# A change to a kernel

A Trainium2 kernel in raw Bass. Each change is traced through the code before it is run; then its result is given, and at the end why.

## The inputs

From the reference program:

~~~python
kernel_name = 'mk_prb_d1_jaxref_r4_495c89'
~~~

The reference program's inputs, by name, type and shape:

~~~text
L0_attn_x: float32 [4, 1024, 512]
L0_attn_log_decay: float32 [16]
L0_attn_Wq: float32 [512, 512]
L0_attn_Wk: float32 [512, 512]
L0_attn_Wv: float32 [512, 512]
L0_attn_Wo: float32 [512, 512]
L0_attn_Wg1: float32 [512, 32]
L0_attn_Wg2: float32 [32, 512]
L0_attn_norm_w: float32 [512]
L0_ffn_Wg: float32 [512, 8]
L0_ffn_w1: float32 [8, 512, 2048]
L0_ffn_w2: float32 [8, 2048, 512]
~~~

## The kernel

This version passes the check below. Parts that the changes do not touch are left out, as marked.

~~~python
from contextlib import ExitStack
import concourse.bass as bass
import numpy as np
from concourse import mybir
F32 = mybir.dt.float32
F32R = mybir.dt.float32r
BF16 = mybir.dt.bfloat16
I32 = mybir.dt.int32
U32 = mybir.dt.uint32
ALU = mybir.AluOpType
ACT = mybir.ActivationFunctionType
AX = mybir.AxisListType
P = 128
BATCH, SEQ, D = 4, 1024, 512
TOKENS = BATCH * SEQ
TILES = TOKENS // P
CHUNKS = SEQ // P
DT = D // P
HEADS, HD = 16, 32
HPG = P // HD
GROUPS = HEADS // HPG
TPG = 4
GT = TPG * P
SUPERS = TILES // TPG
ATTN_UNITS = SUPERS * GROUPS
WSET = ("q", "k", "v", "o")
EPS = 1e-5
EXPERTS, TOP, FF = 8, 2, 2048
# ... lines 29 to 31 left out
FPC = 4
FCHUNKS = FT // FPC
# ... lines 34 to 45 left out
UNITS = 8
UNITS_PER_EXPERT = 2 * FT
WEIGHT_UNITS = 4 * DT
def build(nc, x, log_decay, wq, wk, wv, wo, wg1, wg2, norm_w, w_route, w1, w2, out):
# ... lines 50 to 58 left out
    with ExitStack() as ctx:
# ... lines 60 to 78 left out
        for n in "vqk":
            w_hi[n], w_lo[n] = (asb(f"w{n}_{part}", [P, DT, D], F32R) for part in ("hi", "lo"))
# ... lines 81 to 84 left out
        LOG_HI, LOG_LO = slice(2 * HD, 2 * HD + EXPERTS), slice(2 * HD + EXPERTS, 2 * (HD + EXPERTS))
        LOG_BOTH = slice(LOG_HI.start, LOG_LO.stop)
        logitsT = asb("logitsT", [LOG_BOTH.stop, GT])
        g2_parts = asb("wg2_parts", [P, D], F32R)
        g1T_parts = asb("g1T_parts", [P, GT], F32R)
# ... lines 90 to 97 left out
        before = asb("before", [P, P], BF16)
# ... lines 99 to 116 left out
        tanh_g = asb("tanh_g", [P, GT])
# ... lines 118 to 140 left out
        w_hi["o"], w_lo["o"] = (asb(f"wo_{part}", [P, DT, D], F32R) for part in ("hi", "lo"))
        loading = ExitStack()
        attn_raw = sb("attn_raw", [P, UNITS, D], F32, loading)
# ... lines 144 to 160 left out
        def ffn_chunk(c):
            for name, parts in (("w1_hi", w1_hi), ("w1_lo", w1_lo), ("w2_hi", w2_hi), ("w2_lo", w2_lo)):
                parts[c] = esb(f"{name}{c}", [P, FPC, D], F32R)
# ... lines 164 to 169 left out
            ffn_chunk(c)
        h_hi = [esb(f"h_hi{i}", [P, max(BLOCKS) * P], F32R) for i in range(2)]
        h_lo = [esb(f"h_lo{i}", [P, max(BLOCKS) * P], F32R) for i in range(2)]
        raw = esb("raw_weights", [P, UNITS, D])
        y = esb("y", [P, max(BLOCKS), D])
        x_blocks = esb("x_blocks", [P, D])
        experts_only.close()
# ... lines 177 to 183 stand in the diff
        names = """decays_loaded decay_cols_made small_loaded norm_col_halved consts_made tables_made tables_masked decay_made carry_zero diff_ready
            xn_ready xn_turned xnT_hi_made xnT_lo_made var_ready rstd_ready
            q_projected k_projected v_projected small_projected gate_projected
            q_ready k_ready v_ready g1_hi_made g1_lo_made tanh_ready
            qd_ready kdT_ready kd_turned kd_ready scored masked updated states_ready attended
            gated_ready gated_turned squared mean_sq_ready head_scale_ready normed_ready
            oT_hi_made oT_lo_made out_projected y_ready
            logits_copied logits_turned logits_read takes_ready counted counts_read slots_ready routed
# ... lines 192 to 198 left out
        S = {n: sem(n) for n in names}
# ... lines 200 to 203 left out
        attn_raw_loaded = [sem(f"attn_raw_loaded{i}") for i in range(UNITS)]
        raw_loaded = [sem(f"raw_loaded{i}") for i in range(UNITS)]
# ... lines 206 to 209 left out
        def wait(eng, *pairs):
            for s, v in pairs:
                if v > 0:
                    eng.wait_ge(S[s] if isinstance(s, str) else s, v)
# ... lines 214 to 216 left out
        def expert_blocks(eng, e, main, spare, skipped, used=None):
            used = used or spares_of(eng, e)
            main(0)
            for i in range(SPARES):
                with eng.If(used[i] > 0):
                    spare(1 + i)
                with eng.Else():
                    for name, count in skipped:
                        eng.sem_inc(S[f"{name}{1 + i}"], count)
# ... lines 226 to 253 left out
        def unit_parts(u):
            c, i = u // 8, u % 8
            hi, lo = (w1_hi, w1_lo) if i < FPC else (w2_hi, w2_lo)
            return hi[c][:, i % FPC, :], lo[c][:, i % FPC, :]
        def unit_source(e, u):
            c, i = u // 8, u % 8
            if i < FPC:
                return w1[e].rearrange("(q t d) f -> t q d f", q=QUADS, t=DT)[i, :, :, c * D:(c + 1) * D]
            first = (c * FPC + i % FPC) * P
            return w2[e, first:first + P, :].rearrange("(q d) n -> q d n", q=QUADS)
        def turned_of(u):
            return (turned_odd if u % 2 else turned_even)[:, :]
        def squares_of(u):
            return squares[:, u % 2, :]
        def turned_xn(t):
# ... lines 269 to 277 stand in the diff
        def carried_chunks(u):
            return TPG if u // GROUPS % 2 == 0 else TPG - 1
        def by_chunk(ap):
            return ap.rearrange("p (c s) -> p c s", c=TPG)
        def token_cols(xT, i):
            return xT[:, :, i * P:(i + 1) * P].rearrange("p t (q c) -> p t q c", q=QUADS)
        def by_k_tile(blocks):
            return blocks[:, :].rearrange("p (q t c) -> p t q c", q=QUADS, t=DT)
        @block.sync
        def _(sp):
# ... lines 288 to 294 left out
            def load_residual(t):
                wait(sp, ("y_ready", t - TPG + 1))
                sp.dma_start(x_res[:, t % TPG, :], x_rows[t * P:(t + 1) * P, :]).then_inc(x_res_loaded[t % TPG], 16)
            def store_y(t):
                sp.wait_ge(S["y_ready"], t + 1)
                sp.dma_start(out[t * P:(t + 1) * P, :], y_attn[:, t % 2, :]).then_inc(y_stored[t % 2], 16)
            def store_last_y(nth, j):
                sp.wait_ge(S["y_ready"], TILES - TPG + nth + 1)
                t = TILES - TPG + j
                sp.dma_start(out[t * P:(t + 1) * P, :], x_res[:, j, :]).then_inc(y_stored[t % 2], 16)
            def load_weights(u):
                if u >= UNITS:
                    wait(sp, ("attn_w_lo", u - UNITS + 1))
                w = (wq, wk, wv, wo)[u // DT]
                sp.dma_start(attn_raw[:, u % UNITS, :], w[u % DT * P:(u % DT + 1) * P, :]).then_inc(attn_raw_loaded[u % UNITS], 16)
# ... lines 310 to 312 left out
            for u in range(UNITS):
# ... lines 314 to 322 left out
            for u in range(UNITS, WEIGHT_UNITS):
# ... lines 324 to 326 left out
            def load_unit(e, u):
                wait(sp, ("ffn_lo", UNITS_PER_EXPERT * e + u - UNITS + 1))
                sp.dma_start(raw[:, u % UNITS, :], unit_source(e, u)).then_inc(raw_loaded[u % UNITS], 16)
            for u in range(ATTN_UNITS):
# ... lines 331 to 336 left out
                if u == ATTN_UNITS - GROUPS:
                    sp.wait_ge(S["xn_turned"], TILES)
                    for s in xn_stored:
                        sp.wait_ge(s, 16 * SUPERS)
                    for n in range(UNITS):
# ... lines 342 to 345 left out
                if i == 1 and g > 0:
                    for j in range(TPG):
                        store_y(TPG * (g - 1) + j)
                    if g < SUPERS - 1:
                        store_xn(TPG * (g + 1) + 2)
                        store_xn(TPG * (g + 1) + 3)
                    if g < SUPERS - 2:
                        load_x(TPG * (g + 2) + 2)
                        load_x(TPG * (g + 2) + 3)
                if i == GROUPS - 1:
                    for j in range(TPG):
                        load_residual(TPG * g + j)
                    if g < SUPERS - 2:
                        store_xn(TPG * (g + 2))
                        store_xn(TPG * (g + 2) + 1)
                    if g < SUPERS - 3:
                        load_x(TPG * (g + 3))
                        load_x(TPG * (g + 3) + 1)
            for n in range(UNITS, 2 * UNITS):
# ... lines 365 to 367 left out
            for e in range(EXPERTS):
                for u in range(UNITS if e else 2 * UNITS, UNITS_PER_EXPERT):
                    load_unit(e, u)
                if e < EXPERTS - 1:
                    for u in range(UNITS):
# ... lines 373 to 382 left out
        def _(pool):
# ... lines 384 to 421 left out
            def decayed_k(u):
                pool.wait_ge(S["k_ready"], u + 1)
# ... lines 424 to 428 left out
            def decayed_q(u):
                pool.wait_ge(S["q_ready"], u + 1)
# ... lines 431 to 434 left out
            def mask_tables(first, behind):
                pool.wait_ge(S["tables_made"], behind)
                g_.affine_select(out=intra_decay[:, first:behind, :], in_=intra_decay[:, first:behind, :],
                                 compare_op=ALU.is_ge, fill=0.0, base=0, pattern=[[0, behind - first], [1, P]],
# ... lines 439 to 452 left out
            for first, slots in parts:
                values = unused[:, first:first + slots.shape[2]]
# ... lines 455 to 460 left out
            def route(g, t, i):
                pool.wait_ge(S["slots_ready"], g + 1)
                pool.wait_ge(S["table_init"], 16 * (1 + SPARES))
                pool.indirect_dma_start(table[:, :], bass.IndirectOffsetOnAxis(ap=slot_no[:, t, i:i + 1], axis=0),
                                        record[:, t, i, :], None, bounds_check=EXPERTS * CAP - 1,
                                        oob_is_err=False).then_inc(S["routed"], 16)
            ROUTES = [(t, r) for t in range(TPG) for r in range(TOP)]
            def head_scales(u):
                pool.wait_ge(S["mean_sq_ready"], u + 1)
                g_.tensor_tensor(head_scale[:, u % 2, :], mean_sq[:, u % 2, :], minus_half[:, :], ALU.pow).then_inc(S["head_scale_ready"], 1)
            def first_gathers():
                pool.wait_ge(S["first_rows_ready"], 1)
                for s in xn_stored:
                    pool.wait_ge(s, 16 * SUPERS)
                for i in range(BLOCKS[0]):
                    pool.indirect_dma_start(y[:, i, :], None, xn_dram[:, :],
                                            bass.IndirectOffsetOnAxis(ap=first_row[:, i:i + 1], axis=0),
                                            bounds_check=TOKENS - 1, oob_is_err=False).then_inc(first_gathered[i], 16)
            norm_scale(2)
# ... lines 480 to 504 stand in the diff
                    if g < SUPERS - 2:
                        norm_scale(2 * (g + 2))
                if u == ATTN_UNITS - 3:
                    first_gathers()
            def gather(e, j, only=None):
                for i in range(BLOCKS[j]) if only is None else only:
                    nth, col = FIRST[j] + i, COLUMN[j] + i
# ... lines 512 to 532 left out
            head_scales(ATTN_UNITS - 1)
# ... lines 534 to 555 left out
        def _(act):
# ... lines 557 to 559 left out
            for i in range(GROUPS):
                a.activation(k_decay[:, i, :], cols_left[:, :], ACT.Exp, scale=ld_col[:, i:i + 1])
                a.activation(q_decay[:, i, :], cols_past[:, :], ACT.Exp, scale=ld_col[:, i:i + 1])
            a.activation(chunk_decay[:, :], ld_col[:, :], ACT.Exp, scale=float(P)).then_inc(S["decay_made"], 1)
            def decay_tables(heads):
                act.wait_ge(S["diff_ready"], 1)
                for h in heads:
                    a.activation(intra_decay[:, h, :], diff[:, :], ACT.Exp, scale=ld_row[:, h:h + 1]).then_inc(S["tables_made"], 1)
            decay_tables(range(HPG))
            def xnT_high(t):
                j = t % TPG
                act.wait_ge(S["xn_turned"], t + 1)
                wait(act, ("k_projected", GROUPS * (t // TPG)))
                a.copy(xnT_hi[:, :, j * P:(j + 1) * P], turned_xn(t)).then_inc(S["xnT_hi_made"], 1)
            def weights_high(n, ts=range(DT)):
                if n == "o":
                    act.wait_ge(S["norm_col_halved"], 1)
                for t in ts:
                    u = WSET.index(n) * DT + t
                    act.wait_ge(attn_raw_loaded[u % UNITS], 16 * (u // UNITS + 1))
                    scale = norm_col[:, t:t + 1] if n == "o" else 1.0
                    a.activation(w_hi[n][:, t, :], attn_raw[:, u % UNITS, :], ACT.Copy, scale=scale).then_inc(S["attn_w_hi"], 1)
            def silu_q(u):
                act.wait_ge(S["q_projected"], u + 1)
                wait(act, ("qd_ready", u))
                a.activation(qT[:, :], proj[0][:, :], ACT.Silu).then_inc(S["q_ready"], 1)
            def silu_k(u):
                act.wait_ge(S["k_projected"], u + 1)
                wait(act, ("kdT_ready", u))
                a.activation(kT[:, :], proj[1][:, :], ACT.Silu).then_inc(S["k_ready"], 1)
# ... lines 590 to 600 stand in the diff
                    act.wait_ge(S["v_projected"], TILES)
                if e == 0 and u == FPC:
                    act.wait_ge(S["q_projected"], ATTN_UNITS)
                if e == 0 and u == UNITS:
                    act.wait_ge(S["y_ready"], TILES)
                    for s in y_stored:
                        act.wait_ge(s, 16 * TILES // 2)
                a.copy(unit_parts(u)[0], raw[:, u % UNITS, :]).then_inc(S["ffn_hi"], 1)
            def oT_high(u):
# ... lines 610 to 612 left out
                a.copy(oT_hi[:, u % GROUPS, :], normed[:, :]).then_inc(S["oT_hi_made"], 1)
# ... lines 614 to 622 left out
                xnT_high(t)
            weights_high("k")
            act.wait_ge(S["small_loaded"], 16 * 7)
            a.copy(small_parts[:, :, GATE_HI], small_raw[:, :, 0:HD]).then_inc(S["small_hi"], 1)
            a.copy(small_parts[:, :, LOG_HI], small_raw[:, :, HD:]).then_inc(S["small_hi"], 1)
            decay_tables(range(HPG, EARLY_TABLES))
            weights_high("v")
# ... lines 630 to 635 stand in the diff
            for t in range(1, TPG):
                silu_v(t)
            def first_high(i):
                act.wait_ge(S["x_turned"], i + 1)
                a.copy(xT_hi[0][:, :, i * P:(i + 1) * P],
                       first_bank[i][:, :].rearrange("p (t c) -> p t c", t=DT)).then_inc(S["xT_hi_made"], 1)
# ... lines 642 to 668 stand in the diff
                    gate_high(g + 1)
                    for j in range(TPG):
                        silu_v(TPG * (g + 1) + j)
                if u == ATTN_UNITS - GROUPS:
                    for n in range(FPC):
                        split_high(0, n)
            for i in range(3):
                first_high(i)
            oT_high(ATTN_UNITS - 3)
            square(ATTN_UNITS - 1)
            oT_high(ATTN_UNITS - 2)
            first_high(3)
            oT_high(ATTN_UNITS - 1)
            def expert(e, follows):
                def rows_out(j):
                    for i in range(0, BLOCKS[j], 2):
# ... lines 685 to 688 left out
                        a.activation(y[:, i, :], y_bank[i][:, :], ACT.Copy, scale=slot_gate[:, col:col + 1]
                                     ).then_inc(S[f"spare_y_by_act{j}" if 0 < j < LAST else "y_by_act"], 1)
                def main(j):
                    n, turn = BLOCKS[j], turns(j, follows)
                    for f in range(FT):
# ... lines 694 to 698 left out
                        for de, u in split_units(j, f, follows):
                            split_high(e + de, u)
# ... lines 701 to 705 left out
                def spare(j):
                    for c in range(FCHUNKS + 1):
# ... lines 708 to 710 left out
                        if c > 0:
                            wait(act, (f"spare_turned{j}", FCHUNKS * e + c))
                            a.copy(h_hi[(c - 1) % 2][:, :], xt_bank[(c - 1) % 2][:, :]).then_inc(S[f"spare_hi_made{j}"], 1)
# ... lines 714 to 718 left out
        def _(dve):
# ... lines 720 to 725 left out
            def norm_pair(pair):
                j = pair % 2 * 2
                for i in (j, j + 1):
                    dve.wait_ge(x_in_loaded[i], 16 * (pair // 2 + 1))
                    last = v_.bn_stats(stats[:, i, :], x_in[:, i, :])
                step(last)
# ... lines 732 to 740 left out
            def xnT_low(t):
                j = t % TPG
                cols = slice(j * P, (j + 1) * P)
                dve.wait_ge(S["xnT_hi_made"], t + 1)
                v_.tensor_tensor(xnT_lo[:, :, cols], turned_xn(t), xnT_hi[:, :, cols].bitcast(F32), ALU.subtract).then_inc(S["xnT_lo_made"], 1)
            def weights_low(n, ts=range(DT)):
                for t in ts:
# ... lines 748 to 750 left out
                    if n == "o":
                        ins = v_.scalar_tensor_tensor(w_lo[n][:, t, :], attn_raw[:, u % UNITS, :], norm_col[:, t:t + 1], hi,
                                                      ALU.mult, ALU.subtract)
                    else:
                        ins = v_.tensor_tensor(w_lo[n][:, t, :], attn_raw[:, u % UNITS, :], hi, ALU.subtract)
                    ins.then_inc(S["attn_w_lo"], 1)
            def gate_low(g):
                dve.wait_ge(S["g1_hi_made"], g + 1)
                hi = g1T_parts[0:HD, :].bitcast(F32)
                v_.tensor_tensor(g1T_parts[2 * HD:3 * HD, :], small_bank(g)[0:HD, :], hi, ALU.subtract)
                v_.tensor_copy(g1T_parts[3 * HD:, :], small_bank(g)[GATE_LO, :]).then_inc(S["g1_lo_made"], 1)
            def mask(u, rs):
                dve.wait_ge(S["scored"], u + 1)
                dve.wait_ge(S["tables_masked"], min(u + 1, 3))
                for r in rs:
                    v_.tensor_tensor(by_chunk(scores[:, r, :]), by_chunk(sc[r][:, :]),
                                     decay_cols(intra_decay[:, u % GROUPS * HPG + r, :]), ALU.mult).then_inc(S["masked"], 1)
            def mean_square(u):
                dve.wait_ge(S["squared"], u + 1)
                step(v_.tensor_reduce(sum_sq[:, :], squares_of(u).rearrange("p (b e) -> p b e", e=HD), AX.X, ALU.add))
# ... lines 771 to 777 stand in the diff
                dve.wait_ge(S["consts_made"], 12 + TPG * TOP)
                wait(dve, ("routed", 16 * TOP * TPG * g))
                for t in range(TPG):
                    last = v_.max(ranked[:, t, :], logits[:, t, :])
                step(last)
                best = ranked[:, :, 0:1]
                v_.tensor_tensor(record[:, :, :, 2:], logits[:, :, :].unsqueeze(2).to_broadcast([P, TPG, TOP, EXPERTS]),
# ... lines 785 to 787 left out
                for t in range(TPG):
                    last = v_.max_index(rank_no[:, t, :], ranked[:, t, :], logits[:, t, :])
                step(last)
# ... lines 791 to 795 left out
            def read_counts(g):
                dve.wait_ge(S["counted"], g + 1)
                dve.wait_ge(S["carry_zero"], 1)
                counts = o_bank[:, COUNTS].rearrange("p (t e) -> p t e", e=EXPERTS)
# ... lines 800 to 809 left out
            def states(u):
# ... lines 811 to 816 left out
                step(v_.tensor_tensor(update[:, 0:n, :], by_chunk(t_bank[:, :])[:, 0:n, :],
                                      same_head[:, :].unsqueeze(1).to_broadcast([P, n, P]), ALU.mult))
                if g % 2 == 0:
                    step(v_.scalar_tensor_tensor(state[:, 2, :], update[:, 0, :], decay, update[:, 1, :], ALU.mult, ALU.add))
                    step(v_.scalar_tensor_tensor(state[:, 3, :], state[:, 2, :], decay, update[:, 2, :], ALU.mult, ALU.add))
                    last = v_.scalar_tensor_tensor(carry[:, i, :], state[:, 3, :], decay, update[:, 3, :], ALU.mult, ALU.add)
                else:
                    step(v_.scalar_tensor_tensor(state[:, 1, :], carry[:, i, :], decay, update[:, 0, :], ALU.mult, ALU.add))
                    step(v_.scalar_tensor_tensor(state[:, 2, :], state[:, 1, :], decay, update[:, 1, :], ALU.mult, ALU.add))
                    last = v_.scalar_tensor_tensor(state[:, 3, :], state[:, 2, :], decay, update[:, 2, :], ALU.mult, ALU.add)
                last.then_inc(S["states_ready"], 1)
            def gate_output(u):
                dve.wait_ge(S["attended"], u + 1)
                dve.wait_ge(S["tanh_ready"], u + 1)
                v_.scalar_tensor_tensor(gated[:, :], tanh_g[:, :], 1.0, o_bank[:, :], ALU.add, ALU.mult).then_inc(S["gated_ready"], 1)
                dve.wait_ge(S["gated_ready"], u + 1)
# ... lines 833 to 844 left out
            def add_residual(t, bank):
                wait(dve, ("out_projected", t + 1), (x_res_loaded[t % TPG], 16 * (t // TPG + 1)),
                     (y_stored[t % 2], 16 * (t // 2)), ("pads_init", 16))
                v_.tensor_tensor(y_attn[:, t % 2, :], bank[:, :], x_res[:, t % TPG, :], ALU.add).then_inc(S["y_ready"], 1)
            def split_low(e, u):
                dve.wait_ge(S["ffn_hi"], UNITS_PER_EXPERT * e + u + 1)
                hi, lo = unit_parts(u)
                v_.tensor_tensor(lo, raw[:, u % UNITS, :], hi.bitcast(F32), ALU.subtract).then_inc(S["ffn_lo"], 1)
# ... lines 853 to 856 left out
            def first_low(i):
                dve.wait_ge(S["xT_hi_made"], i + 1)
                part = slice(i * P, (i + 1) * P)
                v_.tensor_tensor(xT_lo[0][:, :, part], first_bank[i][:, :].rearrange("p (t c) -> p t c", t=DT),
                                 xT_hi[0][:, :, part].bitcast(F32), ALU.subtract).then_inc(S["xT_lo_made"], 1)
            def gather_rows(e):
                dve.wait_ge(S["rec_loaded"], 32 * (e + 1))
                step(v_.tensor_scalar(gather_base[:, :], slot_rec[:, :, 0], float(TOKENS - 1), float(QUADS), ALU.min, ALU.mult))
                for q in range(QUADS):
                    for i in range(QUADS):
                        last = v_.tensor_scalar(gather_row[q * 32:(q + 1) * 32, :, i], gather_base[i * 32:(i + 1) * 32, :],
                                                float(q), None, ALU.add)
                last.then_inc(S["gather_rows_ready"], 1)
# ... lines 870 to 906 left out
            for i in range(HPG):
                rows = slice(i * HD, (i + 1) * HD)
                hi = g2_hi[rows, :].bitcast(F32)
                if i == 1:
                    ins = v_.tensor_tensor(g2_parts[rows, :], g2_raw[rows, :], hi, ALU.subtract)
                else:
                    ins = v_.tensor_copy(g2_parts[rows, :], hi)
                ins.then_inc(S["small_lo"], 1)
            v_.tensor_scalar(norm_col[:, :], norm_col[:, :], 0.5, None, ALU.mult).then_inc(S["norm_col_halved"], 1)
            gate_low(0)
# ... lines 917 to 923 left out
            for u in range(ATTN_UNITS):
# ... lines 925 to 933 left out
                states(u)
                if u > 1:
                    turn_back(u - 2)
                if i == 2 and g < SUPERS - 1:
                    for j in range(TPG):
                        xnT_low(TPG * (g + 1) + j)
                elif u > 1:
# ... lines 941 to 946 stand in the diff
                if u == ATTN_UNITS - 3:
                    first_rows()
                if i == 1 and g > 0:
                    add_residual(TPG * (g - 1), proj[0])
                    if g < SUPERS - 1:
                        norm_pair(2 * (g + 1) + 1)
                    add_residual(TPG * (g - 1) + 1, proj[1])
                    if g == SUPERS - 1:
                        for n in range(FPC):
                            split_low(0, n)
                    add_residual(TPG * (g - 1) + 2, proj[0])
                    add_residual(TPG * (g - 1) + 3, proj[1])
                    if g < SUPERS - 1:
                        normalise(TPG * (g + 1) + 2)
                        normalise(TPG * (g + 1) + 3)
# ... lines 962 to 968 stand in the diff
                        norm_pair(2 * (g + 2))
                    read_counts(g + 1)
                    give_slots(g + 1)
                    if g == SUPERS - 2:
                        v_.tensor_scalar(spare_used[:, 0, :], taken[0:1, :], float(MAIN), None, ALU.is_gt)
                        v_.tensor_scalar(spare_used[:, 1, :], taken[0:1, :], float(MAIN + P), None, ALU.is_gt).then_inc(S["spare_known"], 1)
                    else:
                        normalise(TPG * (g + 2))
                        normalise(TPG * (g + 2) + 1)
            scale_heads(ATTN_UNITS - 2)
            turn_back(ATTN_UNITS - 2)
            mean_square(ATTN_UNITS - 1)
            oT_low(ATTN_UNITS - 2)
            for i in range(1, BLOCKS[0] - 1):
                first_low(i)
            split_low(0, FPC)
            split_low(0, FPC + 1)
            first_low(BLOCKS[0] - 1)
            scale_heads(ATTN_UNITS - 1)
            turn_back(ATTN_UNITS - 1)
            oT_low(ATTN_UNITS - 1)
            for n in range(FPC + 2, UNITS):
                split_low(0, n)
            def add_last_residuals(js):
                for j in js:
                    wait(dve, ("out_projected", TILES - TPG + j + 1), (x_res_loaded[j], 16 * SUPERS))
                    v_.tensor_tensor(x_res[:, j, :], last_out_bank[j][:, :], x_res[:, j, :], ALU.add).then_inc(S["y_ready"], 1)
# ... lines 996 to 1039 left out
        def _(pe):
            mm = nc.tensor.matmul
            def product(dest, left, right, k_tiles=1, at=lambda ap, t: ap, at_r=None, between=lambda i: None):
# ... lines 1043 to 1046 left out
                for t in range(k_tiles):
                    for l, r in passes:
                        last = mm(dest, at(left[l], t), at_r(right[r], t), start=(i == 0), stop=(i == n - 1))
                        i += 1
                        between(i)
                return last
            def turn(dest, source, tiles):
                for t in range(tiles):
                    last = nc.tensor.transpose(dest[:, t * P:(t + 1) * P], source[:, t * P:(t + 1) * P], ident[:, :])
                return last
            slab = lambda ap, t: ap[:, t, :]
            xnT, oT = (xnT_hi, xnT_lo), (oT_hi, oT_lo)
            def project(n, u, bank, done, between=lambda i: None):
                cols = slice(u % GROUPS * P, (u % GROUPS + 1) * P)
                product(bank[:, :], (w_hi[n], w_lo[n]), xnT, DT, lambda ap, t: ap[:, t, cols], slab,
                        between).then_inc(S[done], 1)
            def project_v(t, between=lambda i: None):
                cols = slice(t % TPG * P, (t % TPG + 1) * P)
                product(v_bank(t)[:, :], xnT, (w_hi["v"], w_lo["v"]), DT, lambda ap, s: ap[:, s, cols], slab,
                        between).then_inc(S["v_projected"], 1)
            def project_small(g):
                for t in range(DT):
                    for part in xnT:
                        last = mm(small_bank(g)[0:LOG_BOTH.stop, :], small_parts[:, t, :], part[:, t, :],
                                  start=(t == 0 and part is xnT_hi), stop=(t == DT - 1 and part is xnT_lo))
                last.then_inc(S["small_projected"], 1)
            def weights_arrive(n):
                first = WSET.index(n) * DT
                pe.wait_ge(S["attn_w_lo"], first + 1)
                return lambda i: wait(pe, ("attn_w_lo", first + i // 3 + 1)) if i % 3 == 0 and i < 3 * DT else None
            def turn_xn(g, bank_free=lambda j: None):
                for j in range(TPG):
                    pe.wait_ge(S["xn_ready"], TPG * g + j + 1)
                    bank_free(j)
                    turn((xn_bank if g else first_xn_bank)[j], xn[:, j, :], DT).then_inc(S["xn_turned"], 1)
            def score(u):
                pe.wait_ge(S["q_ready"], u + 1)
                pe.wait_ge(S["k_ready"], u + 1)
                wait(pe, ("masked", HPG * u))
                if u % GROUPS == GROUPS - 1 and u < ATTN_UNITS - 1:
                    pe.wait_ge(S["xnT_lo_made"], TPG * (u // GROUPS + 1) + 2)
                for c in range(TPG):
                    part = slice(c * P, (c + 1) * P)
                    for r in range(HPG):
                        rows = slice(r * HD, (r + 1) * HD)
                        last = mm(sc[r][:, part], kT[rows, part], qT[rows, part], start=True, stop=True)
# ... lines 1093 to 1102 stand in the diff
                pe.wait_ge(S["takes_ready"], g + 1)
                wait(pe, ("gated_ready", GROUPS * g))
                first = COUNTS.start
                mm(o_bank[:, first:first + TPG * EXPERTS], before[:, :], takes[:, :, :].rearrange("p t e -> p (t e)"),
                   start=True, stop=False, skip_group_check=True)
                for j in range(TPG):
                    part = slice(first + (j + 1) * EXPERTS, first + (TPG + 1) * EXPERTS)
                    last = mm(o_bank[:, part].rearrange("p (t e) -> p t e", e=EXPERTS), ones[:, :],
                              takes[:, j:j + 1, :].to_broadcast([P, TPG - j, EXPERTS]),
                              start=False, stop=(j == TPG - 1), skip_group_check=True)
                last.then_inc(S["counted"], 1)
            def turn_kd(u):
                pe.wait_ge(S["kdT_ready"], u + 1)
                wait(pe, ("states_ready", u))
# ... lines 1117 to 1127 stand in the diff
                        last = mm(t_bank[rows, c * P + r * HD:c * P + (r + 1) * HD], kd[:, c, rows],
                                  v[:, c, i * P + r * HD:i * P + (r + 1) * HD], start=True, stop=True)
                last.then_inc(S["updated"], 1)
            def attend(u):
                g, i = u // GROUPS, u % GROUPS
                pe.wait_ge(S["counts_read"], g + 1)
                pe.wait_ge(S["states_ready"], u + 1)
                pe.wait_ge(S["qd_ready"], u + 1)
                if g % 2 == 0:
                    first = 1
                    before_chunk = [None, update[:, 0, :], state[:, 2, :], state[:, 3, :]]
                else:
                    first = 0
                    before_chunk = [carry[:, i, :], state[:, 1, :], state[:, 2, :], state[:, 3, :]]
                for c in range(first, TPG):
                    part = slice(c * P, (c + 1) * P)
                    mm(o_bank[:, part], before_chunk[c], qdT[:, part], start=(c == first), stop=False, skip_group_check=True)
                pe.wait_ge(S["masked"], HPG * (u + 1))
                for c in range(TPG):
                    part = slice(c * P, (c + 1) * P)
                    for r in range(HPG):
                        rows = slice(r * HD, (r + 1) * HD)
                        last = mm(o_bank[rows, part], v[:, c, i * P + r * HD:i * P + (r + 1) * HD], scores[:, r, part],
                                  start=False, stop=(c == TPG - 1 and r == HPG - 1), skip_group_check=True)
                last.then_inc(S["attended"], 1)
            def project_out(j, bank, ks, start, stop, last_ready=None):
                part = slice(j * P, (j + 1) * P)
                for t in ks:
                    if t == GROUPS - 1 and last_ready:
                        wait(pe, ("oT_lo_made", last_ready))
                    for l, r in ((0, 0), (0, 1), (1, 0)):
                        last = mm(bank[:, :], oT[l][:, t, part], (w_hi["o"], w_lo["o"])[r][:, t, :],
                                  start=(start and t == ks[0] and l == r == 0), stop=(stop and t == ks[-1] and l == 1))
                if stop:
                    last.then_inc(S["out_projected"], 1)
            def turn_first(i):
                pe.wait_ge(first_gathered[i], 16)
                for t in range(DT):
                    for q in range(QUADS):
                        rows, first = slice(q * HD, (q + 1) * HD), q * P + t * HD
                        last = mm(first_bank[i][rows, t * P:(t + 1) * P], y[:, i, first:first + HD], ident[:, :], start=True, stop=True)
                last.then_inc(S["x_turned"], 1)
            pe.wait_ge(S["consts_made"], 6)
            def first_q_high(j):
                cols = slice(j * P, (j + 1) * P)
                pe.wait_ge(S["xnT_hi_made"], j + 1)
                for t in range(DT):
                    pe.wait_ge(S["attn_w_hi"], t + 1)
                    mm(proj[0][:, cols], w_hi["q"][:, t, 0:P], xnT_hi[:, t, cols], start=(j == t == 0), stop=False,
                       skip_group_check=True)
            turn_xn(0, lambda j: first_q_high(j - 2) if j > 1 else None)
            for j in range(TPG - 2, TPG):
                first_q_high(j)
            def project_first(n, bank, done, passes, starts=True):
                first = WSET.index(n) * DT
                for nth, (w_part, x_part, t) in enumerate(passes):
                    pe.wait_ge(S["attn_w_lo" if w_part is w_lo else "attn_w_hi"], first + t + 1)
                    pe.wait_ge(S["xnT_lo_made" if x_part is xnT_lo else "xnT_hi_made"], TPG)
                    last = mm(bank[:, :], w_part[n][:, t, 0:P], x_part[:, t, :], start=(starts and nth == 0),
                              stop=(nth == len(passes) - 1), skip_group_check=not starts)
                last.then_inc(S[done], 1)
# ... lines 1189 to 1191 left out
            project_first("q", proj[0], "q_projected", lo_hi[:2] + hi_lo + lo_hi[2:], False)
            project_first("k", proj[1], "k_projected", hi_hi + hi_lo + lo_hi)
            pe.wait_ge(S["small_lo"], 2)
            project_small(0)
            project_v(0, weights_arrive("v"))
            turn_logits(0)
            project_v(1)
# ... lines 1199 to 1233 stand in the diff
                        if j == 0:
                            pe.wait_ge(S["q_ready"], u + 2)
                            wait(pe, ("oT_lo_made", TPG * g - 1))
                        elif j == 1:
                            pe.wait_ge(S["k_ready"], u + 2)
                        else:
# ... lines 1240 to 1264 stand in the diff
            for i in range(3):
                turn_first(i)
            project_out(2, last_out_bank[2], (0,), True, False)
            attend(u)
            project_out(3, last_out_bank[3], (0,), True, False)
            pe.wait_ge(S["oT_lo_made"], u - 1)
            for j in range(TPG):
# ... lines 1272 to 1277 left out
            pe.wait_ge(S["gated_ready"], u + 1)
            def finish_out():
                pe.wait_ge(S["oT_lo_made"], ATTN_UNITS)
                for j in range(TPG):
                    project_out(j, last_out_bank[j], (GROUPS - 1,), False, True)
            def expert(e, follows):
                def banks_read(j):
                    if e == j == 0:
                        pe.wait_ge(S["y_ready"], TILES - 1)
                    wait(pe, *evicted(e, j))
                def main(j):
                    n = BLOCKS[j]
                    xT = (xT_hi[j], xT_lo[j])
                    def up(f):
                        if j == 0 and f % FPC == 0:
                            pe.wait_ge(S["ffn_lo"], UNITS_PER_EXPERT * e + 8 * (f // FPC) + FPC)
                        c = f // FPC
                        cols = slice(f % FPC * P, (f % FPC + 1) * P)
                        product(h_bank[f % 2][:, 0:n * P], (w1_hi[c], w1_lo[c]), xT, DT,
                                lambda ap, t: ap[:, t, cols], lambda ap, t: ap[:, t, :]).then_inc(S["h_done"], 1)
                    def down_part(f, i):
                        part, c = slice(i * P, (i + 1) * P), f // FPC
                        hi, lo = h_parts(e, j, f)
                        for l, (hx, wx) in enumerate(((hi, w2_hi), (hi, w2_lo), (lo, w2_hi))):
                            last = mm(y_bank[i][:, :], hx[:, part], wx[c][:, f % FPC, :],
                                      start=(f == 0 and l == 0), stop=(f == FT - 1 and l == 2))
                        if f == FT - 1:
                            last.then_inc(S["y_done"], 1)
                    def down(f):
# ... lines 1307 to 1309 left out
                        if j == 0 and f % FPC == 0:
                            pe.wait_ge(S["ffn_lo"], UNITS_PER_EXPERT * e + 8 * (f // FPC + 1))
# ... lines 1312 to 1319 left out
                    for f in range(FT):
# ... lines 1321 to 1325 left out
                        elif f > 0:
# ... lines 1327 to 1331 left out
                def spare(j):
                    pe.wait_ge(S["xT_lo_made"], SLOT_TILES * (e + 1))
                    for c in range(FCHUNKS + 2):
# ... lines 1335 to 1337 left out
                        if 0 < c <= FCHUNKS:
                            wait(pe, (f"spare_h_ready{j}", FCHUNKS * e + c))
                            turn(xt_bank[(c - 1) % 2], xg[:, (c - 1) % 2, :], FPC).then_inc(S[f"spare_turned{j}"], 1)
                        if c > 1:
# ... lines 1342 to 1345 left out
                            for f in range(FPC):
                                part = slice(f * P, (f + 1) * P)
                                for l, (hx, wx) in enumerate(((h_hi, w2_hi), (h_hi, w2_lo), (h_lo, w2_hi))):
                                    last = mm(y_bank[0][:, :], hx[d % 2][:, part], wx[d][:, f, :],
                                              start=(d == f == l == 0), stop=(d == FCHUNKS - 1 and f == FPC - 1 and l == 2))
                    last.then_inc(S[f"spare_y_done{j}"], 1)
# ... lines 1352 to 1370 left out
~~~

## The check

Each version is built for the chip and then run in the instruction-level simulator with its race detector on. The run must end, and the outputs must be finite and agree with the reference within bounds. A version can fail by a data race, a semaphore race, a deadlock, NaN or inf, wrong values, a read of memory that it has not written, or a refusal by the build. The simulator fills memory that was never written with NaN and refuses most reads of bytes that still belong to an earlier tile.

## Change 1, to the kernel above

~~~diff
--- before.py
+++ after.py
@@ -177,7 +177,7 @@
         banks = [ctx.enter_context(nc.psum_tensor(f"bank{i}", [P, D], F32)) for i in range(8)]
         proj, sc, o_bank, t_bank = banks[0:2], banks[2:6], banks[6], banks[7]
         y_bank, xt_bank, h_bank = [banks[0], banks[1], banks[6], banks[7]], banks[2:4], banks[4:6]
-        first_xn_bank, first_small_bank, first_v_bank, xn_bank = sc, sc[0], sc[1:], [sc[0], sc[1], proj[0], proj[1]]
+        first_xn_bank, first_small_bank, first_v_bank, xn_bank = sc, sc[0], sc[1:], [sc[0], sc[1], proj[1], proj[0]]
         last_out_bank, first_bank = [proj[0], proj[1], sc[0], t_bank], [sc[1], sc[2], sc[3], sc[1]]
         LAST_Y = [0, 1, 3, 2]
         LOGITS, COUNTS = slice(0, TPG * 2 * EXPERTS), slice(TPG * 2 * EXPERTS, (3 * TPG + 1) * EXPERTS)
@@ -269,9 +269,11 @@
             bank = (first_xn_bank if t < TPG else xn_bank)[t % TPG]
             return bank[:, :].rearrange("p (t c) -> p t c", t=DT)
         def small_bank(g):
-            return proj[0] if g else first_small_bank
+            return proj[1] if g else first_small_bank
+        def gate_bank(u):
+            return proj[0] if u < ATTN_UNITS - 1 else proj[1]
         def v_bank(t):
-            return first_v_bank[t] if t < TPG - 1 else proj[1 - t % 2]
+            return first_v_bank[t] if t < TPG - 1 else proj[t % 2]
         EARLY_TABLES = 2 * HPG
         def decay_cols(table_row):
             return table_row.unsqueeze(1).to_broadcast([P, TPG, P])
@@ -480,25 +482,22 @@
             norm_scale(3)
             for u in range(ATTN_UNITS):
                 g, i = u // GROUPS, u % GROUPS
-                ahead = 5 if g else 3
                 if i == 0:
                     pool.wait_ge(S["scored"], u + 1)
-                    for t, r in ROUTES[:ahead]:
+                    for t, r in ROUTES[:2]:
                         route(g, t, r)
-                if u > 1 and i > 0:
-                    head_scales(u - 1)
                 if u < ATTN_UNITS - 1:
                     decayed_k(u + 1)
-                    if u > 0 and i == 0:
+                    if i < 2:
+                        for t, r in ROUTES[2 + 3 * i:5 + 3 * i]:
+                            route(g, t, r)
+                    if u > 0:
                         head_scales(u - 1)
                     decayed_q(u + 1)
+                elif u > 0:
+                    head_scales(u - 1)
                 if u == 0:
                     mask_tables(EARLY_TABLES, HEADS)
-                if u == 1:
-                    head_scales(0)
-                if i == 0:
-                    for t, r in ROUTES[ahead:]:
-                        route(g, t, r)
                 if i == 1 and 0 < g < SUPERS - 1:
                     norm_scale(2 * (g + 1) + 1)
                 if i == GROUPS - 1 and g < SUPERS - 1:
@@ -590,11 +589,13 @@
             def silu_v(t):
                 act.wait_ge(S["v_projected"], t + 1)
                 a.activation(v[:, t % TPG, :], v_bank(t)[:, :], ACT.Silu).then_inc(S["v_ready"], 1)
+            def copy_logits(g):
+                act.wait_ge(S["small_projected"], g + 1)
+                a.copy(logitsT[LOG_BOTH, :], small_bank(g)[LOG_BOTH, :]).then_inc(S["logits_copied"], 1)
             def gate_high(g):
                 act.wait_ge(S["small_projected"], g + 1)
                 a.copy(g1T_parts[0:HD, :], small_bank(g)[0:HD, :])
                 a.copy(g1T_parts[HD:2 * HD, :], small_bank(g)[0:HD, :]).then_inc(S["g1_hi_made"], 1)
-                a.copy(logitsT[LOG_BOTH, :], small_bank(g)[LOG_BOTH, :]).then_inc(S["logits_copied"], 1)
             def split_high(e, u):
                 act.wait_ge(raw_loaded[u % UNITS], 16 * (FPC * e + u // UNITS + 1))
                 if e == 0 and u == 0:
@@ -630,6 +631,7 @@
             a.copy(g2_hi[:, :], g2_raw[:, :]).then_inc(S["small_hi"], 1)
             silu_q(0)
             silu_k(0)
+            copy_logits(0)
             gate_high(0)
             silu_v(0)
             weights_high("o")
@@ -642,27 +644,33 @@
             def turned_high(m, j, i):
                 act.wait_ge(S["x_turned"], m + 1)
                 a.copy(token_cols(xT_hi[j], i), by_k_tile(x_blocks)).then_inc(S["xT_hi_made"], 1)
-            for u in range(ATTN_UNITS):
-                g, i = u // GROUPS, u % GROUPS
+            def copy_kd(u):
                 act.wait_ge(S["kd_turned"], u + 1)
                 n = carried_chunks(u)
                 a.copy(kd[:, 0:n, :], by_chunk(t_bank[:, :])[:, 0:n, :]).then_inc(S["kd_ready"], 1)
+            copy_kd(0)
+            for u in range(ATTN_UNITS):
+                g, i = u // GROUPS, u % GROUPS
                 act.wait_ge(S["gate_projected"], u + 1)
                 wait(act, ("gated_ready", u))
-                a.activation(tanh_g[:, :], proj[1][:, :], ACT.Tanh, scale=0.5).then_inc(S["tanh_ready"], 1)
+                a.activation(tanh_g[:, :], gate_bank(u)[:, :], ACT.Tanh, scale=0.5).then_inc(S["tanh_ready"], 1)
                 if u == 0:
                     decay_tables(range(EARLY_TABLES, HEADS))
                 if u > 0:
                     square(u - 1)
                 if u < ATTN_UNITS - 1:
+                    silu_k(u + 1)
                     silu_q(u + 1)
-                    if u == ATTN_UNITS - 2:
-                        for n in range(FPC, UNITS):
-                            split_high(0, n)
-                    silu_k(u + 1)
                 if i == 2 and g < SUPERS - 1:
                     for j in range(TPG):
                         xnT_high(TPG * (g + 1) + j)
+                if i == GROUPS - 1 and g < SUPERS - 1:
+                    copy_logits(g + 1)
+                if u < ATTN_UNITS - 1:
+                    copy_kd(u + 1)
+                if u == ATTN_UNITS - 2:
+                    for n in range(FPC, UNITS):
+                        split_high(0, n)
                 if 1 < u < ATTN_UNITS - 1:
                     oT_high(u - 2)
                 if i == GROUPS - 1 and g < SUPERS - 1:
@@ -771,7 +779,7 @@
                 v_.tensor_scalar(mean_sq[:, u % 2, :], sum_sq[:, :], 1.0 / (4 * HD), EPS, ALU.mult, ALU.add).then_inc(S["mean_sq_ready"], 1)
             def read_logits(g):
                 dve.wait_ge(S["logits_turned"], g + 1)
-                both = o_bank[:, LOGITS].rearrange("p (t part e) -> p t e part", part=2, e=EXPERTS)
+                both = t_bank[:, LOGITS].rearrange("p (t part e) -> p t e part", part=2, e=EXPERTS)
                 v_.tensor_reduce(logits[:, :, :], both, AX.X, ALU.add).then_inc(S["logits_read"], 1)
             def choose(g):
                 dve.wait_ge(S["logits_read"], g + 1)
@@ -941,6 +949,8 @@
                     oT_low(u - 2)
                 if u == ATTN_UNITS - 1:
                     first_low(0)
+                if i == GROUPS - 1 and g < SUPERS - 1:
+                    gate_low(g + 1)
                 gate_output(u)
                 if i == 2 and g < SUPERS - 1:
                     oT_low(u - 2)
@@ -962,7 +972,6 @@
                     else:
                         first_used = spares_of(dve, 0)
                 if i == GROUPS - 1 and g < SUPERS - 1:
-                    gate_low(g + 1)
                     read_logits(g + 1)
                     choose(g + 1)
                     if g < SUPERS - 2:
@@ -1093,10 +1102,11 @@
                 last.then_inc(S["scored"], 1)
             def turn_logits(g):
                 pe.wait_ge(S["logits_copied"], g + 1)
-                wait(pe, ("gated_ready", GROUPS * g))
+                if g > 0:
+                    pe.wait_ge(S["kd_ready"], GROUPS * g + 1)
                 for j in range(TPG):
                     first = LOGITS.start + j * 2 * EXPERTS
-                    last = nc.tensor.transpose(o_bank[:, first:first + 2 * EXPERTS], logitsT[LOG_BOTH, j * P:(j + 1) * P],
+                    last = nc.tensor.transpose(t_bank[:, first:first + 2 * EXPERTS], logitsT[LOG_BOTH, j * P:(j + 1) * P],
                                                ident[LOG_BOTH, LOG_BOTH])
                 last.then_inc(S["logits_turned"], 1)
             def count(g):
@@ -1117,11 +1127,12 @@
                 turn(t_bank, kdT, carried_chunks(u)).then_inc(S["kd_turned"], 1)
             def project_gate(u):
                 cols = slice(u % GROUPS * P, (u % GROUPS + 1) * P)
-                mm(proj[1][:, :], g2_parts[:, cols], g1T_parts[:, :], start=True, stop=True).then_inc(S["gate_projected"], 1)
+                mm(gate_bank(u)[:, :], g2_parts[:, cols], g1T_parts[:, :], start=True, stop=True).then_inc(S["gate_projected"], 1)
             def update_states(u):
                 g, i = u // GROUPS, u % GROUPS
                 pe.wait_ge(S["kd_ready"], u + 1)
                 pe.wait_ge(S["v_ready"], TPG * (g + 1))
+                pe.wait_ge(S["logits_read"], g + 1)
                 for c in range(carried_chunks(u)):
                     for r in range(HPG):
                         rows = slice(r * HD, (r + 1) * HD)
@@ -1199,35 +1210,42 @@
             project_v(2)
             pe.wait_ge(S["consts_made"], 12)
             count(0)
-            pe.wait_ge(S["q_ready"], 1)
+            pe.wait_ge(S["k_ready"], 1)
             project_v(3)
+            pe.wait_ge(S["logits_read"], 1)
+            turn_kd(0)
             pe.wait_ge(S["g1_lo_made"], 1)
             pe.wait_ge(S["v_ready"], TPG - 1)
             for u in range(ATTN_UNITS - 1):
                 g, i = u // GROUPS, u % GROUPS
                 score(u)
-                turn_kd(u)
                 if i == 0:
+                    update_states(u)
                     pe.wait_ge(S["g1_lo_made"], g + 1)
-                    wait(pe, ("v_ready", TPG * g + TPG - 1))
                 if u == 0:
                     pe.wait_ge(S["small_lo"], 2 + HPG)
+                pe.wait_ge(S["q_ready"], u + 1)
                 if i == 2:
-                    wait(pe, ("y_ready", TPG * g))
+                    wait(pe, ("y_ready", TPG * (g - 1) + TPG - 1))
                 if i == GROUPS - 1:
                     pe.wait_ge(S["xnT_lo_made"], TPG * (g + 2))
                 project_gate(u)
-                pe.wait_ge(S["q_ready"], u + 1)
-                if i == 0:
-                    pe.wait_ge(S["v_ready"], TPG * (g + 1))
+                pe.wait_ge(S["k_ready"], u + 1)
+                if i == 2:
+                    wait(pe, ("y_ready", TPG * g))
+                project("k", u + 1, proj[1], "k_projected")
+                pe.wait_ge(S["tanh_ready"], u + 1)
                 project("q", u + 1, proj[0], "q_projected")
-                update_states(u)
-                pe.wait_ge(S["tanh_ready"], u + 1)
-                project("k", u + 1, proj[1], "k_projected")
                 if i == 2 and g < SUPERS - 1:
                     pe.wait_ge(S["masked"], HPG * (u + 1))
-                    turn_xn(g + 1, lambda j: pe.wait_ge(S["q_ready" if j == 2 else "k_ready"], u + 2) if j > 1 else None)
+                    turn_xn(g + 1, lambda j: pe.wait_ge(S["k_ready" if j == 2 else "q_ready"], u + 2) if j > 1 else None)
+                if i == GROUPS - 1:
+                    pe.wait_ge(S["k_ready"], u + 2)
+                    project_small(g + 1)
+                turn_kd(u + 1)
                 attend(u)
+                if i < GROUPS - 1:
+                    update_states(u + 1)
                 if i == 1 and g > 0:
                     pe.wait_ge(S["attn_w_lo"], WEIGHT_UNITS)
                     for j in range(TPG):
@@ -1240,25 +1258,22 @@
                             wait(pe, ("y_ready", TPG * (g - 1) + j - 1))
                         project_out(j, proj[j % 2], range(GROUPS), True, True, GROUPS * g if j == 0 else None)
                 if i == GROUPS - 1:
+                    turn_logits(g + 1)
                     pe.wait_ge(S["q_ready"], u + 2)
-                    project_small(g + 1)
-                    pe.wait_ge(S["k_ready"], u + 2)
                     project_v(TPG * (g + 1))
                     pe.wait_ge(S["g1_lo_made"], g + 2)
-                    turn_logits(g + 1)
                     project_v(TPG * (g + 1) + 1)
                     pe.wait_ge(S["v_ready"], TPG * (g + 1) + 1)
                     project_v(TPG * (g + 1) + 2)
-                    count(g + 1)
                     pe.wait_ge(S["v_ready"], TPG * (g + 1) + 2)
                     project_v(TPG * (g + 1) + 3)
+                    count(g + 1)
             u = ATTN_UNITS - 1
             score(u)
-            turn_kd(u)
+            pe.wait_ge(S["k_ready"], u + 1)
             project_gate(u)
             pe.wait_ge(S["oT_lo_made"], u - 2)
             project_out(0, last_out_bank[0], (0,), True, False)
-            update_states(u)
             pe.wait_ge(S["tanh_ready"], u + 1)
             project_out(1, last_out_bank[1], (0,), True, False)
             pe.wait_ge(S["masked"], HPG * (u + 1))
~~~

### Trace

1. Diff in order.
 - `xn_bank`: slots 2 and 3 swap proj[0] and proj[1].
 - `small_bank` goes to proj[1]. `gate_bank` is new: proj[0], but proj[1] for unit 31. `v_bank(t)` becomes proj[t % 2].
 - Pool loop: routes split 2+3 at i=0 and 3 at i=1; `head_scales(u - 1)` sits after `decayed_k(u + 1)`.
 - ACT: `copy_logits` leaves `gate_high`; silu_k goes before silu_q; `copy_kd(u + 1)` runs one unit ahead; the split_high block moves behind it.
 - DVE: `read_logits` reads t_bank; `gate_low(g + 1)` goes before `gate_output(u)`.
 - PE: `turn_logits` targets t_bank; `update_states` waits on logits_read; k is projected before q; turn_kd and update_states run one unit ahead; `count` comes last.

2. Counts. Routes per group: ROUTES[:2], [2:5], [5:8] make 8, so routed rises by 128 per group, matching `16 * TOP * TPG * g`. Unit 31 has i=3, so the guard `u < ATTN_UNITS - 1` drops no route. head_scales runs for 0..29 inside the first branch, 30 in the `elif`, 31 after the loop: 32. copy_kd: 0, then 1..31. turn_kd: the same. update_states: i=0 units at their own iteration, the others from the previous one, 31 from u=30. copy_logits: 0, then 1..7. The counts agree.

3. Start-up. PE writes v tile 3 into proj[1]; the reader there is silu_k(0), and `pe.wait_ge(S["k_ready"], 1)` covers it. Does turn_kd(0) overwrite the logits in t_bank? `pe.wait_ge(S["logits_read"], 1)` precedes it. score(0) reuses sc[0..3]; g1_lo_made 1 follows g1_hi_made, which follows copy_logits on ACT's strict FIFO, and v_ready 3 clears sc[1..3]. ACT reaches copy_kd(0) after silu_v(3), whose projection precedes turn_kd(0) on PE, so no loop forms. The preloop call of decayed_k(0) is in left-out lines.

4. Middle trip, proj[0] and proj[1], u=4 (g=1, i=0). update_states(4) waits v_ready 8, so tiles 4..7 in both banks have been read. The gate goes to proj[0] after q_ready 5; k goes to proj[1] after k_ready 5; q overwrites the gate after tanh_ready 5. At u=5 project_out j=0 writes proj[0] after q_ready 7, and j=1 writes proj[1] after k_ready 7. At u=6 the gate waits y_ready 3, which includes tile 2, the last in proj[0]; k waits y_ready 4, which includes tile 3 in proj[1]. For g=0 these values are -1 and 0, which `wait` skips. Each bank's last reader is covered.

5. u=6 continued: turn_xn(2) writes sc[0], sc[1] after masked 28, proj[1] after k_ready 8, proj[0] after q_ready 8, matching the swapped list. xnT_high waits only k_projected, which now no longer implies that q was projected. Could it overwrite xnT under the q matmuls? It also waits `xn_turned`, incremented by transposes issued after q; the Trainium skill's TensorE page says matmuls start and complete in program order. That closes it. At u=7 score waits xnT_lo_made 10 and the gate waits xnT_lo_made 12, releasing sc and then both proj banks.

6. u=7 tail. project_small(2) into proj[1] waits k_ready 9. project_v(8) into proj[0] waits q_ready 9. project_v(9) into proj[1] waits g1_lo_made 3, behind gate_low, itself behind both ACT copies. Tile 10 waits v_ready 9 and tile 11 v_ready 10. g1T_parts is rewritten only after small_projected, later on PE than gate 7. The v buffer is rewritten after attend(7) has been issued ahead of project_v(8).

7. t_bank sequence around u=7: update_states(7) (issued in u=6 after attend(6)); states(7) reads; turn_kd(8) waits states_ready 8; copy_kd(8) reads; turn_logits(2) waits `kd_ready` at GROUPS*2+1 = 9; read_logits reads; update_states(8) waits logits_read 3. Each write follows the preceding read, so no ACT or DVE read meets a PE write in this bank. kd is rewritten by copy_kd(8) only after turn_kd(8), which is after update_states(7) in PE order.

8. Does running ahead let states(u+1) overwrite `state`, `update` or `carry` while attend(u) reads them? update_states(u+1) is issued after attend(u), so the `updated` increment on its last matmul follows it; the exact DVE wait line in states is left out. `scores` is safe too, since score(u+1) comes after attend(u).

9. Hang search, u=7. DVE gate_low(2) now blocks gate_output(7); it needs ACT gate_high(2), behind silu_q(8), copy_logits(2), copy_kd(8) and oT_high(5). copy_kd(8) needs turn_kd(8): states(7) and turn_back(5) both precede gate_low on DVE, and decayed_k(8) is Pool's first act at i=3. Silu_q(8) needs project q after tanh 7, which needs gated_ready 7, not 8. No edge returns to gate_output(7). count(2) waits gated_ready 8 and takes_ready 3, both reached by DVE without count.

10. Pool ordering: decayed_k(u+1) precedes head_scales(u-1) and decayed_q(u+1), so turn_kd(u+1) before attend(u) can proceed even if decayed_q waits for attend(u). Routes need slots_ready, from counts issued before score(4g). In group 7 the last three routes fall at u=29, behind decayed_k(30), whose silu_k(30) needs only PE and ACT work ahead of DVE's first_rows. first_gathers stays behind them on Pool. No cycle appears even if first_rows needs all routes.

11. The o_bank: count starts after gated_ready, and attend(8) waits counts_read 3. Its first matmul clears the bank's bits, so stale counts are not added; when g is even, chunk 0 has no carried matmul and is overwritten where bits are clear.

12. End. u=30: split_high(0,4..7) waits q_projected 32, now after the last k projection, so the weights beneath are free. u=31: gate goes to proj[1] after k_ready 32; project_out(0) uses proj[0] after score's q_ready 32; project_out(1) into proj[1] waits tanh_ready 32; t_bank's project_out(3) follows attend(31), which waited states_ready 32.

13. Operand legality: only bank names change; every PSUM reader is ACT, DVE or none, and no SBUF is added.

14. No fault survives. The riskiest new access is the logits transpose into t_bank between copy_kd(u+1) and update_states(u+1), closed by the kd_ready wait and by `pe.wait_ge(S["logits_read"], g + 1)`. The remaining risk is a left-out wait in Pool or DVE that forms a cycle. The forecast is a pass.

Verdict before the run: it passes the check (chance of passing: 84 in 100).

### Result

The version passed the check. It also gave the right result on a Trainium2 chip.

## Why change 1 passed

A near version deadlocked:

~~~text
DeadlockException: Deadlock detected!
simulate(): machine quiescent with 16 timeline(s) still parked — deadlock:
  Core 0: DVE waits for PL, PL waits for PE, PE waits for DVE.
  The program has branches, so an instruction said to be still to come may never run.
  Core 0: DVE is stuck at I-5961 (TensorTensor, kernel.py:842): head_scale_ready (Sem140) is 0 and must be >= 1. PL I-1049 (TensorTensor, kernel.py:472) would add 1, but comes 14 instructions after I-1022, where PL is stuck; 7 more instructions would add to it.
[cut]
~~~

From that version to this one:

~~~diff
--- before.py
+++ after.py
@@ -489,12 +489,14 @@
                 if u < ATTN_UNITS - 1:
                     decayed_k(u + 1)
-                    if u > 0 and i == 0:
+                    if i < 2:
+                        for t, r in ROUTES[2 + 3 * i:5 + 3 * i]:
+                            route(g, t, r)
+                    if u > 0:
                         head_scales(u - 1)
                     decayed_q(u + 1)
+                elif u > 0:
+                    head_scales(u - 1)
                 if u == 0:
                     mask_tables(EARLY_TABLES, HEADS)
-                if i == 0:
-                    for t, r in ROUTES[2:]:
-                        route(g, t, r)
                 if i == 1 and 0 < g < SUPERS - 1:
                     norm_scale(2 * (g + 1) + 1)
~~~

The place most easily broken is Pool's release of the head scales. DVE consumes one scale per unit, and each release is one `head_scales` call on Pool. The passing loop calls it for every `u > 0`: u=1..30 give units 0..29, `elif u > 0` gives unit 30, and the call after the loop gives 31, so 32 in all.

The near version keeps `if u > 0 and i == 0:`. Its loop calls fall at u=4, 8, ..., 28 (seven), plus the one after the loop: eight. The message agrees: one add by I-1049 and "7 more". The first call is therefore `head_scales(3)` at u=4, while DVE is stuck needing `head_scale_ready` 1. Pool cannot reach that call because it waits for PE, and PE waits for DVE. Which wait holds Pool at I-1022 and which holds PE the message does not name.

In the passing version `head_scales(0)` comes at u=1, behind `decayed_k(2)` and three routes. The rule, from the code and the message, is that Pool must issue each unit's scale before any Pool wait that depends on DVE having used it. The differing lines also move the routes; whether restoring the calls alone would pass is not run.

The trace in hindsight. Step 2 decided it: its tally of 32 `head_scales` calls is what the near version lacks, with eight.

Step 10 is false in "silu_k(30) needs only PE and ACT work": `silu_k` also has `wait(act, ("kdT_ready", u))`, and `score(29)`, ahead of that projection on PE, waits for `masked` 116, which DVE increments. The conclusion that no cycle forms stands.

Left-out lines bear on step 3 (the first `decayed_k`), step 8 (the wait in `states`) and step 10 (the rest of `decayed_k` and `decayed_q`). The pass settles step 14's doubt about a hidden wait forming a cycle, for the simulator and, by the chip run's right result, in that run.

To carry over. When calls on one engine's queue are moved or regrouped under loop conditions, count the increments per trip against the consumer's waits, and check that each call stands ahead of any wait on that queue that depends on its consumer.
